# A change to a kernel

A Trainium2 kernel in raw Bass. Each change is traced through the code before it is run; then its result is given, and at the end why.

## The inputs

From the reference program:

~~~python
kernel_name = 'mk_perceiver_d2_seqx_r8_e801e3'
~~~

The reference program's inputs, by name, type and shape:

~~~text
x: float32 [1, 64, 128]
ctx_1024: float32 [1, 6272, 128]
L0_xattn_W: float32 [128, 128]
L0_xattn_b: float32 [128]
L0_attn_Wq: float32 [128, 128]
L0_attn_Wk: float32 [128, 128]
L0_attn_Wv: float32 [128, 128]
L0_attn_Wo: float32 [128, 128]
L0_attn_Wg1: float32 [128, 8]
L0_attn_Wg2: float32 [8, 128]
L0_attn_ln_w: float32 [128]
L0_attn_ln_b: float32 [128]
L0_ffn_attn_mask: bool [512, 512]
L0_ffn_Wg: float32 [128, 16]
L0_ffn_Wq: float32 [16, 128, 64]
L0_ffn_bq: float32 [16, 64]
L0_ffn_Wkv: float32 [16, 128, 128]
L0_ffn_bkv: float32 [16, 128]
L0_ffn_Wo: float32 [16, 64, 128]
L0_ffn_bo: float32 [128]
L0_ffn_ln_g: float32 [128]
L0_ffn_ln_b: float32 [128]
L1_xattn_qkv_w: float32 [384, 128]
L1_xattn_qkv_b: float32 [384]
L1_xattn_sa_out_w: float32 [128, 128]
L1_xattn_sa_out_b: float32 [128]
L1_xattn_in_proj_w: float32 [384, 128]
L1_xattn_in_proj_b: float32 [384]
L1_xattn_mha_out_w: float32 [128, 128]
L1_xattn_mha_out_b: float32 [128]
L1_xattn_lin1_w: float32 [512, 128]
L1_xattn_lin1_b: float32 [512]
L1_xattn_lin2_w: float32 [128, 512]
L1_xattn_lin2_b: float32 [128]
L1_xattn_ln1_g: float32 [128]
L1_xattn_ln1_b: float32 [128]
L1_xattn_ln2_g: float32 [128]
L1_xattn_ln2_b: float32 [128]
L1_xattn_ln3_g: float32 [128]
L1_xattn_ln3_b: float32 [128]
L1_attn_rms_w: float32 [128]
L1_attn_in_W: float32 [128, 512]
L1_attn_in_b: float32 [512]
L1_attn_conv_w: float32 [256, 4]
L1_attn_conv_b: float32 [256]
L1_attn_A_log: float32 [256, 16]
L1_attn_dbc_W: float32 [256, 48]
L1_attn_dbc_b: float32 [48]
L1_attn_dup_W: float32 [16, 256]
L1_attn_dup_b: float32 [256]
L1_attn_out_W: float32 [256, 128]
L1_attn_out_b: float32 [128]
L1_ffn_W_exp: float32 [128, 512]
L1_ffn_b_exp: float32 [512]
L1_ffn_up_weights: float32 [9, 256, 2, 2]
L1_ffn_up_bias: float32 [512]
L1_ffn_down_weights: float32 [9, 256, 2, 2]
L1_ffn_W_con: float32 [512, 128]
L1_ffn_b_con: float32 [128]
L1_ffn_down_bias: float32 [128]
~~~

## The kernel

This version passes the check below. Parts that the changes do not touch are left out, as marked.

~~~python
from contextlib import ExitStack
import numpy as np
import concourse.bass as bass
from concourse import mybir
T = 64
D = 128
M = 6272
TILES = M // D
CHUNK = 4
CHUNKS = -(-TILES // CHUNK)
HALF0 = 25
HALF1 = TILES - HALF0
H0, HD0 = 16, 8
H1, HD1 = 8, 16
PAIRS = H1 // 2
HV = HD1 + 1
CONSTANTS = 7
STEPS1 = PAIRS * CHUNKS
POOL_FROM = 44
LAG = CHUNKS + 3
N = 16
DI = 256
FF = 512
FB = FF // D
STAGES = 9
LO = 5
RING = 4
EPS = 1e-5
RMS_EPS = 1e-6
NORMS = ["x", "x1", "gated", "ffn", "tgt", "t1", "t2", "t3", "rms", "x4", "x5"]
FIRST = [("W0", D), ("ident", D), ("b0", 1), ("swap", D), ("pair_sum", D), ("stack", T), ("W0T", D)]
KV = [("WvT", D)]
MATS = [("Wq", D), ("Wk", D), ("Wv", D), ("Wg1", HD0), ("Wo", D), ("rotT", D), ("cosT", T), ("sinT", T),
# ... lines 34 to 36 left out
LATE = [("lin1T", FF), ("lin1_b", FB), ("lin2T", FB * D), ("rms_w", 1), ("in_W", 2 * DI), ("in_b", 4),
        ("conv_w", 8), ("conv_b", 2), ("A_log", 2 * N), ("dbc_W", 2 * 48), ("dup_b", 2), ("out_W", 2 * D),
        ("up_bias", FB)]
BFLY = [("exp", FF), ("conT", FF)]
PACKS = {"first": FIRST, "kv": KV, "mats": MATS, "late": LATE, "bfly": BFLY}
ROWS = ["b0", "sa_out_b", "mha_out_b", "lin2_b", "out_b", "b_con", "down_bias"]
WIDE = ["ffn_g", "ffn_b", "ln1_g", "ln1_b", "ln2_g", "ln2_b", "ln3_g", "ln3_b"]
SMALL = [("Wg2", D), ("dup_W", 2 * D), ("dt_b", 1), ("bc_b", 1), ("own", N), ("onesB", D), ("onesC", D),
         ("b_exp", 32), ("coef_lo", LO * 2 * 32), ("coef_hi", (STAGES - LO) * 2 * 16)]
def offsets(entries):
    at, out = 0, {}
    for name, width in entries:
        out[name] = (at, at + width)
        at += width
    return out, at
def build(nc, x_in, ctxT_in, ctxN_in, first_in, kv_in, mats_in, late_in, bfly_in, rows_in, wide_in, small_in, coef_in, out):
    f32 = mybir.dt.float32
    ACT = mybir.ActivationFunctionType
    ALU = mybir.AluOpType
    X = mybir.AxisListType.X
    ctx = ExitStack()
    with ctx:
        sems = {}
        def sem(name):
            if name not in sems:
                sems[name] = ctx.enter_context(nc.semaphore(name))
            return sems[name]
        def sb(name, *shape):
            return ctx.enter_context(nc.sbuf_tensor(name, list(shape), f32))
# ... lines 66 to 71 left out
        def of(p, name, lo=0, hi=None):
            a, b = place[p][name]
            return pack[p][:, a + lo:(a + hi if hi is not None else b)]
        def sm(name, rows):
            a, b = small_at[name]
            return small[0:rows, a:b]
        rows = sb("rows", 1, len(ROWS) * D)
        def row(name):
            i = ROWS.index(name)
            return rows[0:1, i * D:(i + 1) * D]
        wide = sb("wide", T, len(WIDE) * D)
        def wd(name):
            i = WIDE.index(name)
            return wide[:, i * D:(i + 1) * D]
        ident = of("first", "ident")
        ctxT = sb("ctxT", D, M)
        V = sb("V", D, TILES * H1 * HV + 16)
        v_parts = V[:, 0:TILES * H1 * HV].rearrange("p (t h d) -> p t h d", h=H1, d=HV)
        scoresA = sb("scoresA", D, M)
        big = sb("big", D, M)
        ctxN = big[:, :].rearrange("p (t c) -> p t c", c=D)
        scores = [scoresA, big]
        pT = sb("pT", D, 3, CHUNK * D)
        coefs = sb("coefs", D, RING, 2, FF)
# ... lines 96 to 98 left out
        LN = len(NORMS)
# ... lines 100 to 102 left out
        def nm(name):
            i = NORMS.index(name)
            return norm[:, i * D:(i + 1) * D]
        def nth(name):
            return sum(n not in ("ffn", "t3") for n in NORMS[:NORMS.index(name) + 1])
        x1, x2, x3, x4, x5, x6 = (sb(f"x{i}", T, D) for i in range(1, 7))
        used = [0]
        def after(_name, parts, *shape):
            n = int(np.prod(shape))
            flat = V[0:parts, used[0]:used[0] + n]
            used[0] += n
            assert used[0] <= M
            if len(shape) == 1:
                return flat
            names = "abc"[:len(shape)]
            return flat.rearrange(f"p ({' '.join(names)}) -> p {' '.join(names)}", **dict(zip(names, shape)))
        xnT = sb("xnT", D, 2, T)
        qWT, cp = sb("qWT", D, T), sb("cp", D, 1)
        cmax, lsum = sb("cmax", D, 8), sb("lsum", D, 8)
        nmax0, nmaxM, w0, l0, wl, rL, fac = (sb(n, D, 1) for n in ("nmax0", "nmaxM", "w0", "l0", "wl", "rL", "fac"))
        o_sc, attT = sb("o_sc", D, D), sb("attT", D, T)
        xn1T = sb("xn1T", D, 2, T)
        tanh_qk, s2, s2cos, s2sin, qk = (sb(n, D, 2, T) for n in ("tanh_qk", "s2", "s2cos", "s2sin", "qk"))
        q_heads = big[:, 0:H0 * T].rearrange("p (h n) -> p h n", h=H0)
        energy = big[:, 2048:2048 + H0 // 2 * T].rearrange("p (h n) -> p h n", h=H0 // 2)
        g1T, tanh_gate = sb("g1T", HD0, T), sb("tanh_gate", T, D)
        v_halves = sb("v_halves", D, 2, T)
        gated, yT = sb("gated", T, D), sb("yT", D, T)
        x2b, tgtT, vT, t1, z6T = sb("x2b", T, D), sb("tgtT", D, T), sb("vT", D, T), sb("t1", T, D), sb("z6T", D, T)
        xg, x_q, q_all = sb("xg", T, D), sb("x_q", T, D), sb("q_all", D, T)
        q_wide = sb("q_wide", D, H1, T)
        qk1 = sb("qk1", D, H1, T)
        cp1 = sb("cp1", D, PAIRS)
        run_max = sb("run_max", D, 2, CHUNK, D)
        tile_max = sb("tile_max", D, D)
        max1, minus1, rl1 = (sb(n, D, PAIRS) for n in ("max1", "minus1", "rl1"))
        shift_cols, shift = sb("shift_cols", D, D), sb("shift", D, 2, D)
        oS, ca, caT = sb("oS", D, 2, D), sb("ca", T, D), sb("caT", D, T)
        t2, z7T, x7g, x7, hT, t3, x3b = after("t2", T, D), after("z7T", D, T), after("x7g", T, D), after("x7", T, D), after("hT", D, FB, T), after("t3", T, D), sb("x3b", T, D)
        hmT = after("hmT", D, T)
        pad = sb("pad", D, 2, T + 3)
        xc, tanh_xc, xs2 = after("xc", D, 2, T), after("tanh_xc", D, 2, T), after("xs2", D, 2, T)
        gT, tanh_g, gs2 = after("gT", D, 2, T), after("tanh_g", D, 2, T), after("gs2", D, 2, T)
        dtT, bcT = after("dtT", N, T), after("bcT", 2 * N, T)
        bc_own = big[0:2 * N, 0:N * T].rearrange("p (n t) -> p n t", n=N)
        z, zneg, ez, lz, zpos, delta, dx = (after(n, D, 2, T) for n in ("z", "zneg", "ez", "lz", "zpos", "delta", "dx"))
        expA = sb("expA", D, 2, N)
        dA, Bx, hs = (ctxT[:, i * 2 * N * T:(i + 1) * 2 * N * T].rearrange("p (b n t) -> p b n t", b=2, n=N) for i in range(3))
        decay = scoresA[:, 0:2 * N * T].rearrange("p (b n t) -> p b n t", b=2, n=N)
        hC = scoresA[:, 2 * N * T:4 * N * T].rearrange("p (b n t) -> p b n t", b=2, n=N)
        c_rows = big[:, N * T:2 * N * T].rearrange("p (n t) -> p n t", n=N)
        y, yg, xr = after("y", D, 2, T), after("yg", D, 2, T), after("xr", T, D)
        x6T, h6T, gl6 = after("x6T", D, T), after("h6T", D, FB, T), after("gl6", D, FB, T)
        hidden = {"up": [of("bfly", "exp"), sb("upB", D, FF)[:]], "dn": [of("bfly", "conT"), sb("dnB", D, FF)[:]]}
        partner = sb("partner", D, FF)
        wup, wdn = hidden["up"][STAGES % 2], after("wdn", D, FB, D)
        b_lo, b_hi = [sm("b_exp", 16), sb("b_lo", 16, 32)[:]], [sb("b_hiA", 32, 16)[:], sb("b_hiB", 32, 16)[:]]
        b_partner = sb("b_partner", 32, 32)
        beff = after("beff", D, FB)
        PS = ctx.enter_context(nc.psum_tensor("PS", [D, 8, 512], f32))
        S_BANKS, T_BANKS, O_BANKS, F_BANKS = (0, 1, 6, 2), (2, 3), (4, 7), (5, 6)
        def width(c):
            return min(CHUNK, TILES - CHUNK * c) * D
        STEPS = [("up", k) for k in range(STAGES)] + [("dn", k) for k in reversed(range(STAGES))]
        def by_pool(n):
            return n >= POOL_FROM and n % 4 == 3
        def shifts(n):
            pool_ = sum(by_pool(i) for i in range(n + 1))
            return n + 1 - pool_, pool_
        def by_tile(ap):
            return ap.rearrange("p (t q) -> p t q", q=D)
        def shift_of(n):
            g, c = divmod(n, CHUNKS)
            return shift[:, g % 2:g % 2 + 1, :].to_broadcast([D, width(c) // D, D])
        def chunk1(n):
            g, c = divmod(n, CHUNKS)
            return scores[g % 2][:, 512 * c:512 * c + width(c)]
        def ctxT_pieces(j):
            a = HALF0 * D
            return (1024 * j, min(1024 * j + 1024, a)), (a + 1024 * j, min(a + 1024 * j + 1024, M))
        def ctxN_pieces(j):
            return (8 * j, min(8 * j + 8, HALF0)), (HALF0 + 8 * j, min(HALF0 + 8 * j + 8, TILES))
        block = ctx.enter_context(nc.Block())
        @block.sync
        def _(sp):
            sp.dma_start(x[:], x_in).then_inc(sem("x_in"), 16)
            sp.dma_start(pack["first"][:], first_in).then_inc(sem("first_in"), 16)
            for j in range(4):
# ... lines 191 to 203 left out
            sp.dma_start(wide[:], wide_in).then_inc(sem("wide_in"), 16)
            sp.dma_start(pack["late"][:], late_in).then_inc(sem("late_in"), 16)
            for i in range(2 * STAGES):
                if i >= RING:
                    sp.wait_ge(sem("coefs_used"), i - RING + 1)
                sp.dma_start(coefs[:, i % RING, :, :].rearrange("p j f -> p (j f)"), coef_in[i:i + 1, :].to_broadcast([D, 2 * FF])).then_inc(sem(f"coefs_in{i % RING}"), 16)
            sp.wait_ge(sem("x6"), 1)
            sp.dma_start(out, x6[:]).then_inc(sem("stored"), 16)
            sp.wait_ge(sem("stored"), 16)
        @block.gpsimd
        def _(pool):
            def rsqrt(name):
                i = NORMS.index(name)
                pool.wait_ge(sem("var_ready"), i + 1)
                pool.tensor_tensor(rstd[:, i:i + 1], var_eps[:, i:i + 1], half_power[:], ALU.pow).then_inc(sem("rstd_ready"), 1)
            steps = [0]
            def link(ins):
                steps[0] += 1
                ins.then_inc(sem("pool_step"), 1)
                pool.wait_ge(sem("pool_step"), steps[0])
            def butterfly(dst, src, t, coef, stride):
                def half(ap, h):
                    return ap.rearrange("p (n h s) -> p n h s", h=2, s=stride)[:, :, h, :]
                for h in range(2):
                    link(pool.tensor_tensor(half(t, h), half(src, 1 - h), half(coef[:, 1, :], h), ALU.mult))
                link(pool.tensor_tensor(dst, src, coef[:, 0, :], ALU.mult))
                link(pool.tensor_tensor(dst, dst, t, ALU.add))
            stages = iter(enumerate(STEPS))
            def stage(n=1):
                for _ in range(n):
                    i, (which, k) = next(stages)
                    bufs, m = hidden[which], i % STAGES
                    pool.wait_ge(sem(f"coefs_in{i % RING}"), 16 * (i // RING + 1))
                    butterfly(bufs[(m + 1) % 2], bufs[m % 2], partner[:], coefs[:, i % RING], 1 << k)
                    pool.sem_inc(sem("coefs_used"), 1)
# ... lines 239 to 255 left out
            rsqrt("tgt")
            rsqrt("t1")
            pool.wait_ge(sem("normed"), nth("t1"))
            link(pool.tensor_tensor(xg[:], nm("t1"), wd("ln1_g"), ALU.mult))
            pool.tensor_tensor(x_q[:], xg[:], wd("ln1_b"), ALU.add).then_inc(sem("x_q"), 1)
            pool.tensor_tensor(x3b[:], x3[:], wd("ln3_b"), ALU.add).then_inc(sem("x3b"), 1)
            stage(2)
            pool.wait_ge(sem("b_hi"), 1)
            hi = sm("coef_hi", 32).rearrange("p (k j f) -> p k j f", k=STAGES - LO, j=2)
            for k in range(STAGES - LO):
                butterfly(b_hi[(k + 1) % 2], b_hi[k % 2], b_partner[:, 0:16], hi[:, k], 1 << k)
            pool.sem_inc(sem("b_up"), 1)
            stage(STAGES - 3)
            pool.sem_inc(sem("up_done"), 1)
            stage(STAGES - 3)
            for m in range(STEPS1):
                if by_pool(m):
                    pool.wait_ge(sem("shift"), m // CHUNKS + 1)
                    pool.wait_ge(sem("s1_out"), m + 1)
                    pool.wait_ge(sem("run_max"), m + 1)
                    t = by_tile(chunk1(m))
                    pool.tensor_tensor(t, t, shift_of(m), ALU.add).then_inc(sem("shifted_pool"), 1)
            stage(1)
            rsqrt("t2")
            pool.wait_ge(sem("normed"), nth("t2"))
            link(pool.tensor_tensor(x7g[:], nm("t2"), wd("ln2_g"), ALU.mult))
            pool.tensor_tensor(x7[:], x7g[:], wd("ln2_b"), ALU.add).then_inc(sem("x7"), 1)
            rsqrt("t3")
            rsqrt("rms")
            rsqrt("x4")
            pool.wait_ge(sem("normed"), nth("x4"))
            pool.tensor_tensor(xr[:], nm("x4"), x4[:], ALU.add).then_inc(sem("xr"), 1)
            stage(2)
            pool.sem_inc(sem("dn_done"), 1)
            pool.wait_ge(sem("delta"), 1)
            pool.wait_ge(sem("expA"), 1)
            pool.tensor_tensor(dA[:, 1], delta[:, 1:2, :].to_broadcast([D, N, T]), expA[:, 1, :].unsqueeze(2).to_broadcast([D, N, T]), ALU.mult).then_inc(sem("dA1"), 1)
            pool.wait_ge(sem("scanned"), 1)
            for h in range(2):
                n = slice(h * N // 2, (h + 1) * N // 2)
                pool.wait_ge(sem("c_rows"), h + 1)
                pool.tensor_tensor(hC[:, 0, n], c_rows[:, n], hs[:, 0, n], ALU.mult).then_inc(sem("hC0"), 1)
            rsqrt("x5")
        @block.scalar
        def _(act):
            A = act.activation
            fills = iter(range(CHUNKS))
            def fill(n=1):
                for _ in range(n):
                    c = next(fills)
                    act.wait_ge(sem("fill"), c + 1)
                    A(v_parts[:, c * CHUNK:c * CHUNK + width(c) // D, :, 0:HD1], PS[:, F_BANKS[c % 2], 0:width(c)].rearrange("p (t h d) -> p t h d", h=H1, d=HD1),
                      ACT.Copy).then_inc(sem("fill_out"), 1)
            act.wait_ge(sem("nmax0"), 1)
            for j in range(7):
                P, w = (D, 512) if j < 6 else (T, D)
                s = scoresA[0:P, 512 * j:512 * j + w]
                A(s, s, ACT.Exp, bias=nmax0[0:P], accum_out=lsum[0:P, j:j + 1]).then_inc(sem("exp0"), 1)
            act.wait_ge(sem("nmaxM"), 1)
            A(w0[:], nmax0[:], ACT.Exp, scale=-1.0, bias=nmaxM[:]).then_inc(sem("w0"), 1)
            fill(2)
            act.wait_ge(sem("qkT"), 1)
            A(tanh_qk[:], PS[:, 0, 0:2 * T].rearrange("p (a n) -> p a n", a=2), ACT.Tanh, scale=0.5).then_inc(sem("tanh_qk"), 1)
            act.wait_ge(sem("g1"), 1)
            A(g1T[:], PS[0:HD0, 1, 0:T], ACT.Copy).then_inc(sem("g1T"), 1)
            act.wait_ge(sem("v0"), 1)
            act.wait_ge(sem("constants"), CONSTANTS)
            for h in range(2):
                P = slice(T * h, T * h + T)
                A(v_halves[P, h, :], PS[P, 2, T * h:T * h + T], ACT.Copy).then_inc(sem("v_halves"), 1)
            act.wait_ge(sem("gate"), 1)
            A(tanh_gate[:], PS[0:T, 7, 256:256 + D], ACT.Tanh, scale=0.5).then_inc(sem("tanh_gate"), 1)
            fill(8)
            act.wait_ge(sem("v1"), 1)
            A(vT[:], PS[:, 1, 0:T], ACT.Identity, bias=of("mats", "sa_bv")).then_inc(sem("vT"), 1)
            fill(3)
            act.wait_ge(sem("late_in"), 16)
            A(expA[:].rearrange("p b n -> p (b n)"), of("late", "A_log"), ACT.Exp).then_inc(sem("expA"), 1)
            act.wait_ge(sem("b_turned"), 1)
            A(b_hi[0], PS[0:32, 7, 384:400], ACT.Copy).then_inc(sem("b_hi"), 1)
            for n in range(STEPS1 + LAG + 1):
                if n < STEPS1:
                    act.wait_ge(sem("s1"), n + 1)
                    if n >= 2 * CHUNKS:
                        act.wait_ge(sem("pv"), n - 2 * CHUNKS + 1)
                    A(chunk1(n), PS[:, S_BANKS[n % 4], 0:width(n % CHUNKS)], ACT.Copy).then_inc(sem("s1_out"), 1)
                if n > LAG:
                    m = n - LAG - 1
                    by_dve, pooled = shifts(m)
                    if by_pool(m):
                        act.wait_ge(sem("shifted_pool"), pooled)
                    else:
                        act.wait_ge(sem("shifted"), by_dve)
                    A(chunk1(m), chunk1(m), ACT.Exp).then_inc(sem("exp1"), 1)
            act.wait_ge(sem("lin1_b"), 1)
            for b in (2, 3):
                A(hT[:, b, :], PS[:, 1, T * (b - 2):T * (b - 1)], ACT.Relu, bias=of("late", "lin1_b", b, b + 1)).then_inc(sem("h_act"), 1)
            act.wait_ge(sem("gate1"), 1)
            for b in range(2):
                A(gT[:, b, :], PS[:, 1, T * b:T * b + T], ACT.Identity, bias=of("late", "in_b", 2 + b, 3 + b)).then_inc(sem("gT"), 1)
            act.wait_ge(sem("gT"), 2)
            A(tanh_g[:], gT[:], ACT.Tanh, scale=0.5).then_inc(sem("tanh_g"), 1)
            act.wait_ge(sem("xc"), 1)
            A(tanh_xc[:], xc[:], ACT.Tanh, scale=0.5).then_inc(sem("tanh_xc"), 1)
            act.wait_ge(sem("dt_low"), 1)
            A(dtT[:], PS[0:N, 2, 0:T], ACT.Identity, scale=0.5, bias=sm("dt_b", N)).then_inc(sem("dtT"), 1)
            act.preload_act_table_set("natural_log_exp_and_others")
            act.wait_ge(sem("zneg"), 1)
            A(ez[:], zneg[:], ACT.Exp).then_inc(sem("ez"), 1)
            act.wait_ge(sem("ez"), 1)
            A(lz[:], ez[:], ACT.Ln, bias=1.0).then_inc(sem("lz"), 1)
            for b in range(2):
                act.wait_ge(sem(f"dA{b}"), 1)
                A(decay[:, b, :, 1:T], dA[:, b, :, 1:T], ACT.Exp, scale=-1.0).then_inc(sem("decay"), 1)
            for h in range(2):
                act.wait_ge(sem("c_wide"), h + 1)
                A(c_rows[:, h * N // 2:(h + 1) * N // 2, :], PS[:, 2 + h, :].rearrange("p (n t) -> p n t", t=T), ACT.Copy).then_inc(sem("c_rows"), 1)
            act.wait_ge(sem("dn_turned"), 1)
            A(wdn[:, :, :], PS[:, 7, :].rearrange("p (b c) -> p b c", b=FB), ACT.Copy).then_inc(sem("wdn"), 1)
            act.preload_act_table(ACT.Gelu)
            act.wait_ge(sem("beff"), 1)
            act.wait_ge(sem("h6"), 1)
            for b in range(FB):
                A(gl6[:, b, :], PS[:, 0, T * b:T * b + T], ACT.Gelu, bias=beff[:, b:b + 1]).then_inc(sem("gelu"), 1)
        @block.vector
        def _(dve):
            steps = [0]
            def link(ins):
                steps[0] += 1
                ins.then_inc(sem("dve_step"), 1)
                dve.wait_ge(sem("dve_step"), steps[0])
            def variance(name, src, scale=1.0, eps=EPS):
                i = NORMS.index(name)
                link(dve.bn_stats(stats[:, 6 * i:6 * i + 6], src))
                link(dve.bn_aggr(mv[:, 2 * i:2 * i + 2], stats[:, 6 * i:6 * i + 6]))
                dve.tensor_scalar(var_eps[:, i:i + 1], mv[:, 2 * i + 1:2 * i + 2], scale, eps, ALU.mult, ALU.add).then_inc(sem("var_ready"), 1)
            def normalise(name, src, mean_of=None):
                i, m = NORMS.index(name), NORMS.index(mean_of or name)
                dve.wait_ge(sem("rstd_ready"), i + 1)
                dve.tensor_scalar(nm(name), src, mv[:, 2 * m:2 * m + 1], rstd[:, i:i + 1], ALU.subtract, ALU.mult).then_inc(sem("normed"), 1)
            def layer_norm(name, src):
                variance(name, src)
                normalise(name, src)
            def norm_onto(name, dst, src, gain, base):
                i = NORMS.index(name)
                link(dve.scalar_tensor_tensor(nm(name), src, mv[:, 2 * i:2 * i + 1], gain, ALU.subtract, ALU.mult))
                dve.wait_ge(sem("rstd_ready"), i + 1)
                link(dve.scalar_tensor_tensor(dst, nm(name), rstd[:, i:i + 1], base, ALU.mult, ALU.add))
            dve.memset(v_parts[:, :, :, HD1:HV], 1.0).then_inc(sem("constants"), 1)
# ... lines 405 to 412 left out
            dve.wait_ge(sem("norm_turned"), 1)
            dve.tensor_copy(xnT[:], PS[:, 7, 0:T].unsqueeze(1).to_broadcast([D, 2, T])).then_inc(sem("norm_columns"), 1)
            dve.wait_ge(sem("qW"), 1)
            dve.tensor_copy(qWT[:], PS[:, 7, 64:64 + T]).then_inc(sem("qWT"), 1)
            link(dve.tensor_copy(cp[:], PS[:, 7, 128:129]))
            for j in range(7):
                P, w = (D, 512) if j < 6 else (T, D)
                dve.wait_ge(sem("s0"), j + 1)
                dve.tensor_scalar(scoresA[0:P, 512 * j:512 * j + w], PS[0:P, S_BANKS[j % 2], 0:w], cp[0:P], None,
# ... lines 422 to 427 left out
            for c in range(7):
                w = 512 if c < 6 else D
                dve.wait_ge(sem("turned0"), c + 1)
                if c >= 3:
# ... lines 432 to 448 left out
            dve.wait_ge(sem("norm_turned"), 2)
            dve.tensor_copy(xn1T[:], PS[:, 4, 0:T].unsqueeze(1).to_broadcast([D, 2, T])).then_inc(sem("norm_columns"), 1)
            dve.wait_ge(sem("tanh_qk"), 1)
            dve.scalar_tensor_tensor(s2[:], tanh_qk[:], 1.0, PS[:, 0, 0:2 * T].rearrange("p (a n) -> p a n", a=2), ALU.add, ALU.mult).then_inc(sem("s2"), 1)
            dve.wait_ge(sem("s2"), 1)
            link(dve.tensor_tensor(s2cos[:], s2[:], of("mats", "cosT").unsqueeze(1).to_broadcast([D, 2, T]), ALU.mult))
            dve.wait_ge(sem("rotated"), 1)
            link(dve.tensor_tensor(s2sin[:], PS[:, 3, 0:2 * T].rearrange("p (a n) -> p a n", a=2), of("mats", "sinT").unsqueeze(1).to_broadcast([D, 2, T]), ALU.mult))
            link(dve.tensor_tensor(qk[:], s2cos[:], s2sin[:], ALU.add))
            for h in range(2):
                dve.tensor_tensor(q_heads[:, 8 * h:8 * h + 8, :], qk[:, 0:1, :].to_broadcast([D, 8, T]),
                                  of("mats", "head", 8 * h, 8 * h + 8).unsqueeze(2).to_broadcast([D, 8, T]), ALU.mult).then_inc(sem("q_heads"), 1)
            dve.wait_ge(sem("energy"), 1)
            dve.tensor_tensor(energy[:, :, :], PS[:, 0, :].rearrange("p (h n) -> p h n", h=8),
                              of("mats", "causal").unsqueeze(1).to_broadcast([D, 8, T]), ALU.mult).then_inc(sem("masked"), 1)
            dve.wait_ge(sem("tanh_gate"), 1)
            dve.wait_ge(sem("lin_att"), 1)
# ... lines 466 to 487 left out
            link(dve.tensor_scalar(q_all[:], PS[:, 4, 256:256 + T], of("mats", "bq"), None, ALU.add))
            dve.tensor_tensor(q_wide[:, 2:H1, :], q_all[:].unsqueeze(1).to_broadcast([D, H1 - 2, T]),
                              of("mats", "head1", 2, H1).unsqueeze(2).to_broadcast([D, H1 - 2, T]), ALU.mult).then_inc(sem("q_wide"), 1)
            def queries(h):
                dve.wait_ge(sem("qk1"), h + 1)
                cols = slice(0, 2) if h == 0 else slice(2, H1)
                dve.tensor_copy(qk1[:, cols, :], PS[:, 2 + h, 0:(2 if h == 0 else 6) * T].rearrange("p (h n) -> p h n", n=T)).then_inc(sem("qk1_out"), 1)
                dve.tensor_copy(cp1[:, 0:1] if h == 0 else cp1[:, 1:PAIRS], PS[:, 2 + h, 480:481] if h == 0 else PS[:, 2 + h, 481:484]).then_inc(sem("cp1"), 1)
            queries(0)
            dve.wait_ge(sem("cp1"), 1)
            for n in range(STEPS1 + LAG + 6):
# ... lines 499 to 504 left out
                if 1 <= n <= STEPS1:
# ... lines 506 to 508 left out
                    if c == 0:
                        dve.tensor_copy(m, s).then_inc(sem("run_max"), 1)
                    else:
                        dve.wait_ge(sem("run_max"), n - 1)
                        dve.tensor_tensor(m, m, s, ALU.max).then_inc(sem("run_max"), 1)
# ... lines 514 to 519 left out
                if c == 0 and 1 <= g <= PAIRS:
                    dve.wait_ge(sem("max_turned"), g)
                    link(dve.tensor_reduce(max1[:, g - 1:g], PS[:, 3, 0:D], X, ALU.max))
                    link(dve.tensor_scalar(minus1[:, g - 1:g], max1[:, g - 1:g], cp1[:, g - 1:g], -1.0, ALU.add, ALU.mult))
                    dve.tensor_scalar(shift_cols[:], minus1[:, g - 1:g].to_broadcast([D, D]), cp1[:, g - 1:g], None, ALU.add).then_inc(sem("shift_cols"), 1)
                if c == 1 and 1 <= g <= PAIRS:
                    dve.wait_ge(sem("shift_rows"), g)
                    dve.tensor_copy(shift[:, (g - 1) % 2, :], PS[:, 3, D:2 * D]).then_inc(sem("shift"), 1)
                done, late = divmod(n - LAG - CHUNKS - 2, CHUNKS)
                if 0 <= done < PAIRS and late == 1:
                    dve.wait_ge(sem("pv"), (done + 1) * CHUNKS)
                    dve.tensor_copy(oS[:, done % 2, :], PS[:, O_BANKS[done % 2], 0:D]).then_inc(sem("oS"), 1)
                if 0 <= done < PAIRS and late == 3:
                    dve.wait_ge(sem("heads"), done + 1)
                    link(dve.reciprocal(rl1[:, done:done + 1], PS[:, 5, HD1:HV]))
                    for p in range(2):
                        P = slice(T * p, T * p + T)
# ... lines 537 to 545 left out
            dve.wait_ge(sem("b_columns"), 1)
            dve.tensor_tensor(beff[:], PS[:, 6, 0:FB], of("late", "up_bias"), ALU.add).then_inc(sem("beff"), 1)
            dve.wait_ge(sem("norm_turned"), 6)
            dve.tensor_scalar(z7T[:], PS[:, 2, 0:T], of("mats", "ln2_g"), of("mats", "ln2_b"), ALU.mult, ALU.add).then_inc(sem("norm_columns"), 1)
            dve.wait_ge(sem("lin1_a"), 1)
            for b in (0, 1):
                dve.tensor_scalar(hT[:, b, :], PS[:, 0, T * b:T * b + T], of("late", "lin1_b", b, b + 1), 0.0, ALU.add, ALU.max).then_inc(sem("h_dve"), 1)
            dve.wait_ge(sem("ff"), 1)
            dve.wait_ge(sem("x7"), 1)
# ... lines 555 to 563 left out
            dve.wait_ge(sem("rmsT"), 1)
            dve.tensor_scalar(hmT[:], PS[:, 2, 256:256 + T], of("late", "rms_w"), None, ALU.mult).then_inc(sem("hmT"), 1)
            dve.wait_ge(sem("x_in1"), 1)
            dve.wait_ge(sem("constants"), CONSTANTS)
            for b in range(2):
                dve.tensor_scalar(pad[:, b, 3:3 + T], PS[:, 0, T * b:T * b + T], of("late", "in_b", b, b + 1), None, ALU.add).then_inc(sem("pad"), 1)
            dve.wait_ge(sem("pad"), 2)
            for k in range(4):
                for b in range(2):
                    w = of("late", "conv_w", 4 * b + k, 4 * b + k + 1)
                    if k == 0:
                        ins = dve.tensor_scalar(xc[:, b, :], pad[:, b, 0:T], w, of("late", "conv_b", b, b + 1), ALU.mult, ALU.add)
                    else:
                        ins = dve.scalar_tensor_tensor(xc[:, b, :], pad[:, b, k:k + T], w, xc[:, b, :], ALU.mult, ALU.add)
                    ins.then_inc(sem("taps"), 1)
                dve.wait_ge(sem("taps"), 2 * k + 2)
            dve.sem_inc(sem("xc"), 1)
            dve.wait_ge(sem("tanh_g"), 1)
            dve.scalar_tensor_tensor(gs2[:], tanh_g[:], 1.0, gT[:], ALU.add, ALU.mult).then_inc(sem("gs2"), 1)
            dve.wait_ge(sem("tanh_xc"), 1)
            dve.scalar_tensor_tensor(xs2[:], tanh_xc[:], 1.0, xc[:], ALU.add, ALU.mult).then_inc(sem("xs2"), 1)
            dve.memset(decay[:, :, :, 0:1], 0.0).then_inc(sem("decay_zero"), 1)
            dve.wait_ge(sem("bc"), 1)
            link(dve.tensor_scalar(bcT[:], PS[0:2 * N, 3, 0:T], 0.5, sm("bc_b", 2 * N), ALU.mult, ALU.add))
            def bc_half(h):
                n = slice(h * N // 2, (h + 1) * N // 2)
                dve.tensor_tensor(bc_own[:, n, :], bcT[:].unsqueeze(1).to_broadcast([2 * N, N // 2, T]),
                                  sm("own", 2 * N)[:, n].unsqueeze(2).to_broadcast([2 * N, N // 2, T]), ALU.mult).then_inc(sem("bc_own"), 1)
            bc_half(0)
            dve.wait_ge(sem("dt"), 1)
            for b in range(2):
                dve.tensor_scalar(z[:, b, :], PS[:, 4, T * b:T * b + T], of("late", "dup_b", b, b + 1), None, ALU.add).then_inc(sem("z"), 1)
            dve.wait_ge(sem("z"), 2)
            dve.scalar_tensor_tensor(zneg[:], z[:], -1.0, z[:], ALU.mult, ALU.min).then_inc(sem("zneg"), 1)
            bc_half(1)
            link(dve.tensor_scalar(zpos[:], z[:], 0.0, None, ALU.max))
            dve.wait_ge(sem("xs2"), 1)
            dve.wait_ge(sem("lz"), 1)
            dve.tensor_tensor(delta[:], zpos[:], lz[:], ALU.add).then_inc(sem("delta"), 1)
            dve.wait_ge(sem("delta"), 1)
            dve.wait_ge(sem("expA"), 1)
            dve.tensor_tensor(dA[:, 0], delta[:, 0:1, :].to_broadcast([D, N, T]), expA[:, 0, :].unsqueeze(2).to_broadcast([D, N, T]), ALU.mult).then_inc(sem("dA0"), 1)
            link(dve.scalar_tensor_tensor(dx[:], delta[:], 0.5, xs2[:], ALU.mult, ALU.mult))
            dve.wait_ge(sem("b_wide"), 2)
            dve.wait_ge(sem("decay_zero"), 1)
            for b in range(2):
                link(dve.tensor_tensor(Bx[:, b], PS[:, 0:2, :].rearrange("p k (n t) -> p (k n) t", t=T), dx[:, b:b + 1, :].to_broadcast([D, N, T]), ALU.mult))
                dve.wait_ge(sem("decay"), b + 1)
                flat = [a[:, b].rearrange("p n t -> p (n t)") for a in (hs, decay, Bx)]
                dve.tensor_tensor_scan(flat[0], flat[1], flat[2], 0.0, ALU.mult, ALU.add).then_inc(sem("scanned"), 1)
            dve.wait_ge(sem("gs2"), 1)
            for b in range(2):
                if b == 0:
                    dve.wait_ge(sem("hC0"), 2)
                else:
                    dve.wait_ge(sem("scanned"), 2)
                    dve.wait_ge(sem("c_rows"), 2)
                    link(dve.tensor_tensor(hC[:, b], c_rows, hs[:, b], ALU.mult))
                link(dve.reduce_sum(y[:, b, :], hC[:, b].rearrange("p n t -> p t n"), X))
                dve.scalar_tensor_tensor(yg[:, b, :], y[:, b, :], 0.5, gs2[:, b, :], ALU.mult, ALU.mult).then_inc(sem("yg"), 1)
            dve.wait_ge(sem("ssm"), 1)
            dve.wait_ge(sem("xr"), 1)
            link(dve.tensor_tensor(x5[:], PS[0:T, 4, 256:256 + D], xr[:], ALU.add))
            layer_norm("x5", x5[:])
            dve.wait_ge(sem("norm_turned"), 7)
            dve.tensor_copy(x6T[:], PS[:, 1, 0:T]).then_inc(sem("norm_columns"), 1)
            dve.wait_ge(sem("ff6"), 1)
            dve.tensor_tensor(x6[:], PS[0:T, 2, 128:128 + D], x5[:], ALU.add).then_inc(sem("x6"), 1)
        @block.tensor
        def _(pe):
            mm = pe.matmul
            def turn(out_, in_):
                return pe.transpose(out_, in_, ident[0:T, 0:T])
            fills = iter(range(CHUNKS))
            def fill(n=1):
                for _ in range(n):
                    c = next(fills)
                    if c >= 2:
                        pe.wait_ge(sem("fill_out"), c - 1)
                    if c == 0:
                        pe.wait_ge(sem("kv_in"), 16)
                        for j in range(4):
                            pe.wait_ge(sem(f"ctxT_in{j}"), 32 if j < 3 else 16)
                    for t in range(width(c) // D):
                        tile = CHUNK * c + t
                        ins = mm(PS[:, F_BANKS[c % 2], D * t:D * t + D], ctxT[:, D * tile:D * tile + D], of("kv", "WvT"), start=True, stop=True)
                    ins.then_inc(sem("fill"), 1)
            pe.wait_ge(sem("first_in"), 16)
            pe.wait_ge(sem("normed"), nth("x"))
# ... lines 653 to 657 left out
            for j in range(7):
                pe.wait_ge(sem(f"ctxT_in{j // 2}"), 32 if j < 6 else 16)
                if j >= 2:
                    pe.wait_ge(sem("s0_out"), j - 1)
                bank = PS[:, S_BANKS[j % 2], :]
                if j < 6:
                    a = HALF0 * D + 512 * j
                    mm(bank[0:T, :], qWT[:], ctxT[:, 512 * j:512 * j + 512], start=True, stop=True)
                    mm(bank[T:D, :], qWT[:], ctxT[:, a:a + 512], start=True, stop=True).then_inc(sem("s0"), 1)
                else:
                    mm(bank[0:T, 0:D], qWT[:], ctxT[:, 512 * j:512 * j + D], start=True, stop=True).then_inc(sem("s0"), 1)
            pe.wait_ge(sem("nmax0"), 1)
            mm(PS[:, 7, 130:131], of("first", "swap"), nmax0[:], start=True, stop=True).then_inc(sem("nmax_other"), 1)
            pe.wait_ge(sem("constants"), CONSTANTS)
            for c in range(8):
# ... lines 673 to 679 left out
                if c >= 1:
                    pe.wait_ge(sem("pT0"), c)
                    j = (c - 1) // 2
                    pe.wait_ge(sem(f"ctxN_in{j}"), 32 if j < 3 else 16)
                    for t in range(CHUNK * (c - 1), min(CHUNK * c, HALF0)):
                        w = pT[:, (c - 1) % 3, (t % CHUNK) * D:(t % CHUNK + 1) * D]
# ... lines 686 to 694 left out
            pe.wait_ge(sem("ones_ready"), 1)
            mm(PS[0:T, 3, 256:256 + D], ones[:], row("b0"), start=True, stop=False)
            pe.wait_ge(sem("attT"), 1)
            mm(PS[0:T, 3, 256:256 + D], attT[:], of("first", "W0T"), start=False, stop=True).then_inc(sem("xattn"), 1)
            fill(2)
            pe.wait_ge(sem("mats_in"), 16)
# ... lines 701 to 734 left out
            mm(PS[:, 1, 0:T], of("mats", "saWvT"), tgtT[:], start=True, stop=True).then_inc(sem("v1"), 1)
            mm(PS[0:T, 2, 128:128 + D], ones[:], row("sa_out_b"), start=True, stop=False)
            pe.wait_ge(sem("vT"), 1)
            mm(PS[0:T, 2, 128:128 + D], vT[:], of("mats", "sa_outT"), start=False, stop=True).then_inc(sem("sa"), 1)
            fill(3)
            pe.wait_ge(sem("normed"), nth("t1"))
# ... lines 741 to 748 left out
            def score(n):
                g, c = divmod(n, CHUNKS)
                if n == 3:
                    pe.wait_ge(sem("cp1"), 1)
                if n == CHUNKS:
                    pe.wait_ge(sem("qk1_out"), 2)
                if n >= 4:
                    pe.wait_ge(sem("s1_out"), n - 3)
                for t in range(width(c) // D):
                    a = 512 * c + D * t
                    ins = mm(PS[:, S_BANKS[n % 4], D * t:D * t + D], ctxT[:, a:a + D], qk1[:, 2 * g:2 * g + 2, :].rearrange("p a n -> p (a n)"), start=True, stop=True)
                ins.then_inc(sem("s1"), 1)
            def apply_weights(n):
                g, c = divmod(n, CHUNKS)
                pe.wait_ge(sem("exp1"), n + 1)
                if g >= 2 and c == 0:
                    pe.wait_ge(sem("oS"), g - 1)
                for p in range(2):
                    for t in range(width(c) // D):
                        tile = CHUNK * c + t
                        a = (tile * H1 + 2 * g + p) * HV
                        ins = mm(PS[32 * t:32 * t + 32, O_BANKS[g % 2], T * p:T * p + T], V[:, a:a + 32], chunk1(n)[:, D * t + T * p:D * t + T * p + T],
                                 start=(c == 0 and p == 0), stop=(p == 1 and tile + CHUNK >= TILES))
                ins.then_inc(sem("pv"), 1)
# ... lines 773 to 776 left out
            for n in range(STEPS1 + LAG + 6):
# ... lines 778 to 793 left out
                if c == 1 and 1 <= g <= PAIRS:
                    pe.wait_ge(sem("shift_cols"), g)
                    mm(PS[:, 3, D:2 * D], shift_cols[:], ident, start=True, stop=True).then_inc(sem("shift_rows"), 1)
                done, late = divmod(n - LAG - CHUNKS - 2, CHUNKS)
                if 0 <= done < PAIRS and late == 2:
                    pe.wait_ge(sem("oS"), done + 1)
                    if done:
# ... lines 801 to 803 left out
            turn(PS[:, 0, 0:T], ca[:]).then_inc(sem("caT"), 1)
            mm(PS[0:T, 1, 256:256 + D], ones[:], row("mha_out_b"), start=True, stop=False)
            pe.wait_ge(sem("caT_out"), 1)
            mm(PS[0:T, 1, 256:256 + D], caT[:], of("mats", "mha_outT"), start=False, stop=True).then_inc(sem("mha"), 1)
            pe.wait_ge(sem("b_up"), 1)
            b_up = b_hi[(STAGES - LO) % 2]
# ... lines 810 to 816 left out
            for b in (2, 3, 0, 1):
                ins = mm(PS[:, b // 2, T * (b % 2):T * (b % 2) + T], of("late", "lin1T", D * b, D * b + D), z7T[:], start=True, stop=True)
                if b % 2:
                    ins.then_inc(sem("lin1_b" if b == 3 else "lin1_a"), 1)
            mm(PS[0:T, 2, 128:128 + D], ones[:], row("lin2_b"), start=True, stop=False)
            pe.wait_ge(sem("h_act"), 2)
            pe.wait_ge(sem("h_dve"), 2)
            for b in range(FB):
                ins = mm(PS[0:T, 2, 128:128 + D], hT[:, b, :], of("late", "lin2T", D * b, D * b + D), start=False, stop=(b == FB - 1))
            ins.then_inc(sem("ff"), 1)
            pe.wait_ge(sem("normed"), nth("rms"))
            turn(PS[:, 2, 256:256 + T], nm("rms")).then_inc(sem("rmsT"), 1)
            pe.wait_ge(sem("hmT"), 1)
            for b in range(4):
                ins = mm(PS[:, b // 2, T * (b % 2):T * (b % 2) + T], of("late", "in_W", D * b, D * b + D), hmT[:], start=True, stop=True)
                if b % 2:
                    ins.then_inc(sem("x_in1" if b == 1 else "gate1"), 1)
            pe.wait_ge(sem("xs2"), 1)
            dbc = of("late", "dbc_W").rearrange("p (b j) -> p b j", b=2)
            for b in range(2):
                ins = mm(PS[0:N, 2, 0:T], dbc[:, b, 0:N], xs2[:, b, :], start=(b == 0), stop=(b == 1))
            ins.then_inc(sem("dt_low"), 1)
            for b in range(2):
                ins = mm(PS[0:2 * N, 3, 0:T], dbc[:, b, N:3 * N], xs2[:, b, :], start=(b == 0), stop=(b == 1))
            ins.then_inc(sem("bc"), 1)
            pe.wait_ge(sem("dtT"), 1)
            for b in range(2):
                ins = mm(PS[:, 4, T * b:T * b + T], sm("dup_W", N)[:, D * b:D * b + D], dtT[:], start=True, stop=True)
            ins.then_inc(sem("dt"), 1)
            own = bc_own.rearrange("p n t -> p (n t)")
            for name, bank, done in (("onesB", 0, "b_wide"), ("onesC", 2, "c_wide")):
                for h in range(2):
                    pe.wait_ge(sem("bc_own"), h + 1 if bank == 0 else 2)
                    mm(PS[:, bank + h, :], sm(name, 2 * N), own[:, 512 * h:512 * h + 512], start=True, stop=True).then_inc(sem(done), 1)
            pe.wait_ge(sem("dn_done"), 1)
            for b in range(FB):
                ins = pe.transpose(PS[:, 7, D * b:D * b + D], hidden["dn"][STAGES % 2][:, D * b:D * b + D], ident)
            ins.then_inc(sem("dn_turned"), 1)
            pe.wait_ge(sem("z"), 2)
            mm(PS[0:T, 4, 256:256 + D], ones[:], row("out_b"), start=True, stop=False)
            for b in range(2):
                pe.wait_ge(sem("yg"), b + 1)
                ins = mm(PS[0:T, 4, 256:256 + D], yg[:, b, :], of("late", "out_W", D * b, D * b + D), start=False, stop=(b == 1))
            ins.then_inc(sem("ssm"), 1)
            pe.wait_ge(sem("normed"), nth("x5"))
            turn(PS[:, 1, 0:T], nm("x5")).then_inc(sem("norm_turned"), 1)
            mm(PS[0:T, 2, 128:128 + D], ones[:], row("b_con"), start=True, stop=False)
            mm(PS[0:T, 2, 128:128 + D], ones[:], row("down_bias"), start=False, stop=False)
            pe.wait_ge(sem("up_done"), 1)
            pe.wait_ge(sem("norm_columns"), 7)
            for b in range(FB):
                ins = mm(PS[:, 0, T * b:T * b + T], wup[:, D * b:D * b + D], x6T[:], start=True, stop=True)
            ins.then_inc(sem("h6"), 1)
            pe.wait_ge(sem("wdn"), 1)
            for b in range(FB):
                pe.wait_ge(sem("gelu"), b + 1)
                ins = mm(PS[0:T, 2, 128:128 + D], gl6[:, b, :], wdn[:, b, :], start=False, stop=(b == FB - 1))
            ins.then_inc(sem("ff6"), 1)
def shape_constants():
    eye = np.eye(D, dtype=np.float32)
    c = {"ident": eye, "swap": np.roll(eye, T, axis=0)}
    c["pair_sum"] = np.tile(np.eye(T, dtype=np.float32), (2, 2))
    c["stack"] = np.tile(np.eye(T, dtype=np.float32), (2, 1))
    inv = 1.0 / np.float32(10000.0) ** (np.arange(0, HD0, 2, dtype=np.float32) / np.float32(HD0))
    ang = np.arange(T, dtype=np.float32)[:, None] * inv[None, :].astype(np.float32)
    c["cosT"] = np.tile(np.cos(ang).T, (2 * H0, 1))
    c["sinT"] = np.tile(np.sin(ang).T, (2 * H0, 1))
    rot = np.zeros((D, D), np.float32)
    for i in range(D):
        rot[i, i + 4 if i % 8 < 4 else i - 4] = -1.0 if i % 8 < 4 else 1.0
    c["rotT"] = rot.T
    r = np.arange(D)
    c["head"] = (r[:, None] // HD0 == np.arange(H0)[None, :]).astype(np.float32)
    c["causal"] = (r[:, None] % T <= np.arange(T)[None, :]).astype(np.float32) * np.float32(0.125)
    c["head1"] = (r[:, None] // HD1 == np.arange(H1)[None, :]).astype(np.float32) * np.float32(HD1 ** -0.5)
    c["sumsel"] = np.tile(np.eye(32, dtype=np.float32), (4, 1))
    n = np.arange(2 * N)
    c["own"] = (n[:, None] % N == np.arange(N)[None, :]).astype(np.float32)
    c["onesB"] = np.repeat((n[:, None] < N).astype(np.float32), D, axis=1)
    c["onesC"] = np.repeat((n[:, None] >= N).astype(np.float32), D, axis=1)
    return c
def stage_weights(w, turned):
    f = np.arange(FF)
    out = np.empty((STAGES, 2, FF), w.dtype)
    for k in range(STAGES):
        s = 1 << k
        pair, second = (f // (2 * s)) * s + f % s, (f // s) % 2
        out[k, 0] = w[k, pair, second, second]
        i, j = (1 - second, second) if turned else (second, 1 - second)
        out[k, 1] = w[k, pair, i, j]
    return out
def kernel(**inputs):
# ... lines 909 to 912 left out
    def col(v):
        return v.reshape(-1, D).T
    def blocks(w):
        return w.reshape(-1, D, w.shape[1]).transpose(1, 0, 2).reshape(D, -1)
    in_proj, in_proj_b = a["L1_xattn_in_proj_w"], a["L1_xattn_in_proj_b"]
    up_w, dn_w = stage_weights(a["L1_ffn_up_weights"], False), stage_weights(a["L1_ffn_down_weights"], True)
    coef_lo = up_w[:LO].reshape(LO, 2, 16, 32).transpose(2, 0, 1, 3).reshape(16, -1)
    coef_hi = up_w[LO:].reshape(STAGES - LO, 2, 16, 32).transpose(3, 0, 1, 2).reshape(32, -1)
    conv = a["L1_attn_conv_w"]
    values = dict(c)
    values.update({
# ... lines 924 to 933 left out
        "conv_w": blocks(conv), "conv_b": col(a["L1_attn_conv_b"]), "A_log": blocks(a["L1_attn_A_log"]),
        "dbc_W": blocks(a["L1_attn_dbc_W"]), "dup_b": col(a["L1_attn_dup_b"]), "out_W": blocks(a["L1_attn_out_W"]),
        "up_bias": col(a["L1_ffn_up_bias"]),
        "exp": a["L1_ffn_W_exp"], "conT": a["L1_ffn_W_con"].T,
# ... lines 938 to 956 left out
    }
    nc = bacc.Bacc("TRN2", target_bir_lowering=False, num_devices=1)
    arrays = {k: np.ascontiguousarray(v) for k, v in arrays.items()}
    aps = {k: nc.dram_tensor(k, v.shape, mybir.dt.from_np(v.dtype), kind="ExternalInput").ap() for k, v in arrays.items()}
    out = nc.dram_tensor("out", (T, D), mybir.dt.float32, kind="ExternalOutput").ap()
# ... lines 962 to 965 left out
~~~

## The check

Each version is built for the chip and then run in the instruction-level simulator with its race detector on. The run must end, and the outputs must be finite and agree with the reference within bounds. A version can fail by a data race, a semaphore race, a deadlock, NaN or inf, wrong values, a read of memory that it has not written, or a refusal by the build. The simulator fills memory that was never written with NaN and refuses most reads of bytes that still belong to an earlier tile.

## Change 1, to the kernel above

~~~diff
--- before.py
+++ after.py
@@ -150,6 +150,7 @@
         dA, Bx, hs = (ctxT[:, i * 2 * N * T:(i + 1) * 2 * N * T].rearrange("p (b n t) -> p b n t", b=2, n=N) for i in range(3))
         decay = scoresA[:, 0:2 * N * T].rearrange("p (b n t) -> p b n t", b=2, n=N)
         hC = scoresA[:, 2 * N * T:4 * N * T].rearrange("p (b n t) -> p b n t", b=2, n=N)
+        b_rows = big[:, 2 * N * T:3 * N * T].rearrange("p (n t) -> p n t", n=N)
         c_rows = big[:, N * T:2 * N * T].rearrange("p (n t) -> p n t", n=N)
         y, yg, xr = after("y", D, 2, T), after("yg", D, 2, T), after("xr", T, D)
         x6T, h6T, gl6 = after("x6T", D, T), after("h6T", D, FB, T), after("gl6", D, FB, T)
@@ -290,6 +291,11 @@
             pool.wait_ge(sem("delta"), 1)
             pool.wait_ge(sem("expA"), 1)
             pool.tensor_tensor(dA[:, 1], delta[:, 1:2, :].to_broadcast([D, N, T]), expA[:, 1, :].unsqueeze(2).to_broadcast([D, N, T]), ALU.mult).then_inc(sem("dA1"), 1)
+            pool.wait_ge(sem("dx"), 1)
+            for h in range(2):
+                n = slice(h * N // 2, (h + 1) * N // 2)
+                pool.wait_ge(sem("b_rows"), h + 1)
+                pool.tensor_tensor(Bx[:, 1, n], b_rows[:, n], dx[:, 1:2, :].to_broadcast([D, N // 2, T]), ALU.mult).then_inc(sem("Bx1"), 1)
             pool.wait_ge(sem("scanned"), 1)
             for h in range(2):
                 n = slice(h * N // 2, (h + 1) * N // 2)
@@ -364,6 +370,9 @@
             A(ez[:], zneg[:], ACT.Exp).then_inc(sem("ez"), 1)
             act.wait_ge(sem("ez"), 1)
             A(lz[:], ez[:], ACT.Ln, bias=1.0).then_inc(sem("lz"), 1)
+            for h in range(2):
+                act.wait_ge(sem("b_wide"), h + 1)
+                A(b_rows[:, h * N // 2:(h + 1) * N // 2, :], PS[:, h, :].rearrange("p (n t) -> p n t", t=T), ACT.Copy).then_inc(sem("b_rows"), 1)
             for b in range(2):
                 act.wait_ge(sem(f"dA{b}"), 1)
                 A(decay[:, b, :, 1:T], dA[:, b, :, 1:T], ACT.Exp, scale=-1.0).then_inc(sem("decay"), 1)
@@ -603,16 +612,20 @@
             dve.wait_ge(sem("delta"), 1)
             dve.wait_ge(sem("expA"), 1)
             dve.tensor_tensor(dA[:, 0], delta[:, 0:1, :].to_broadcast([D, N, T]), expA[:, 0, :].unsqueeze(2).to_broadcast([D, N, T]), ALU.mult).then_inc(sem("dA0"), 1)
-            link(dve.scalar_tensor_tensor(dx[:], delta[:], 0.5, xs2[:], ALU.mult, ALU.mult))
+            dve.scalar_tensor_tensor(dx[:], delta[:], 0.5, xs2[:], ALU.mult, ALU.mult).then_inc(sem("dx"), 1)
+            dve.wait_ge(sem("dx"), 1)
             dve.wait_ge(sem("b_wide"), 2)
             dve.wait_ge(sem("decay_zero"), 1)
             for b in range(2):
-                link(dve.tensor_tensor(Bx[:, b], PS[:, 0:2, :].rearrange("p k (n t) -> p (k n) t", t=T), dx[:, b:b + 1, :].to_broadcast([D, N, T]), ALU.mult))
+                if b == 1:
+                    dve.wait_ge(sem("Bx1"), 2)
+                else:
+                    link(dve.tensor_tensor(Bx[:, b], PS[:, 0:2, :].rearrange("p k (n t) -> p (k n) t", t=T), dx[:, b:b + 1, :].to_broadcast([D, N, T]), ALU.mult))
                 dve.wait_ge(sem("decay"), b + 1)
                 flat = [a[:, b].rearrange("p n t -> p (n t)") for a in (hs, decay, Bx)]
                 dve.tensor_tensor_scan(flat[0], flat[1], flat[2], 0.0, ALU.mult, ALU.add).then_inc(sem("scanned"), 1)
             dve.wait_ge(sem("gs2"), 1)
-            for b in range(2):
+            for b in (1, 0):
                 if b == 0:
                     dve.wait_ge(sem("hC0"), 2)
                 else:
@@ -854,9 +867,9 @@
             ins.then_inc(sem("dn_turned"), 1)
             pe.wait_ge(sem("z"), 2)
             mm(PS[0:T, 4, 256:256 + D], ones[:], row("out_b"), start=True, stop=False)
-            for b in range(2):
-                pe.wait_ge(sem("yg"), b + 1)
-                ins = mm(PS[0:T, 4, 256:256 + D], yg[:, b, :], of("late", "out_W", D * b, D * b + D), start=False, stop=(b == 1))
+            for b in (1, 0):
+                pe.wait_ge(sem("yg"), 2 - b)
+                ins = mm(PS[0:T, 4, 256:256 + D], yg[:, b, :], of("late", "out_W", D * b, D * b + D), start=False, stop=(b == 0))
             ins.then_inc(sem("ssm"), 1)
             pe.wait_ge(sem("normed"), nth("x5"))
             turn(PS[:, 1, 0:T], nm("x5")).then_inc(sem("norm_turned"), 1)
~~~

### Trace

1. The hunks, in order.
 - `b_rows` is a new view, `big[:, 2048:3072]` as [128, 16, 64].
 - Pool gains a wait on `dx`, two waits on `b_rows`, and two products into `Bx[:, 1, n]`, each incrementing `Bx1`.
 - ACT gains two copies from PSUM banks 0 and 1 into `b_rows`, after waits on `b_wide`.
 - DVE turns the link on `dx` into a named semaphore, drops its own `Bx[:, 1]` product in favour of `wait_ge(sem("Bx1"), 2)`, and runs the output loop as (1, 0).
 - PE runs the `out_W` accumulation as (1, 0), waiting on `yg` at 2 - b, with stop at b == 0.

2. Place and layout of `b_rows`. N * T = 1024, so `bc_own` is columns 0..1023 on 32 partitions, `c_rows` is 1024..2047 and `b_rows` is 2048..3071 of 6272. No overlap among the three. Earlier tenants of 2048..3071 are `ctxN`, `energy` (2048..2559) and the score chunks of odd g. The last chunk readers are the `apply_weights` matmuls. Can ACT write before they finish? ACT waits `b_wide`, incremented by PE matmuls issued after them; the Trainium skill states that matmuls complete in program order. ACT's own exponentials and the Pool and DVE shifts on those chunks precede the `exp1` waits on PE. The old bytes are therefore dead.

3. ACT copies. For h = 0, `PS[:, 0, :]` is 512 columns, viewed as 8 x 64, into `b_rows[:, 0:8, :]`; for h = 1, bank 1 goes into rows 8..15. The onesB matmuls put `own[:, 512*h:512*h+512]` into bank h, and `own` is (n t), so bank h holds n = 8h..8h+7. That matches the old DVE view `(k n) t`. Source and destination are both fp32, and ACT may read PSUM.

4. Pool products. h = 0 takes n = 0..7 after `b_rows` 1; h = 1 takes n = 8..15 after `b_rows` 2. Operands are `b_rows` (big), `dx` (a slice of V) and `Bx` (ctxT), all SBUF, so the rule that GpSimd has no PSUM access is kept. `dx[:, 1:2, :]` broadcasts to [128, 8, 64], the same shape as `Bx[:, 1, n]`. `dx` is complete, because its increment sits on the producing instruction and Pool waits for 1. Old ctxT readers on PE ended long before: `delta`, and hence `dx`, depends on PE's `dt`, issued after the scores. Each write is ordered.

5. Could the new waits close a cycle? ACT issues `lz`, then waits `b_wide` 1 and 2.
 - PE's `b_wide` needs `dt` to have been issued and `bc_own` 1 then 2. DVE does `bc_half(0)` before the `dt` wait and `bc_half(1)` just after `zneg`, before its `lz` wait. PE therefore reaches `b_wide` 2 without any later ACT work.
 - DVE gets `lz`, then makes `delta`, `dA0`, `dx` and `Bx[:, 0]`, and waits `decay` 1, which ACT issues after the `b_rows` copies and `dA0`.
 - Pool makes `dA1`, waits `dx` 1, `b_rows` 1 and 2, and issues both products. None needs `scanned`.
 - DVE then scans b = 0 (`scanned` 1), waits `Bx1` 2 and `decay` 2, and scans b = 1. ACT gets `dA1` before Pool's new waits, so `decay` 2 arrives.
 - Pool proceeds to `scanned` 1 and `c_rows` for `hC0`. ACT's `c_rows` copies follow both decays and need only PE's `c_wide`.
 The chain ends with no cycle.

6. Reordered output loop. For b = 1 first, DVE waits `scanned` 2 and `c_rows` 2, makes `hC[:, 1]`, reduces, and raises `yg` to 1. For b = 0 it waits `hC0` 2 and raises `yg` to 2. On PE, b = 1 waits 2 - 1 = 1 and b = 0 waits 2, each with its own `out_W` block. Does the accumulation stay one group? The `out_b` matmul has start=True and both products start=False, with stop on the last issued, b == 0. The sum is the same apart from rounding.
 The pre-existing `hC` reduce reads b = 0 data by Pool after `hC0` 2, so nothing there moved out of protection.

7. Same-engine dependencies on DVE. The old `link` made DVE wait for `dx`; the replacement increments `dx` and waits `dx` 1 at once, so `Bx[:, 0]` reads finished data. Removing the b = 1 link leaves `Bx1` 2 before the scan; each Pool increment signals writes landed. The `link` counter counts its own calls, so fewer links shift no constant. Every semaphore that gained a waiter (`b_wide`) still has one incrementing engine.

8. Banks 0 and 1 are now read by two engines. ACT reads them for `b_rows`; DVE reads `PS[:, 0:2, :]` for `Bx[:, 0]` after `b_wide` 2, with no wait on `b_rows`. Is this pair ordered? No: DVE's next dependence on ACT past `lz` is `decay`, after the product. It is a read against a read, so no value can be torn by memory order. The Trainium skill's PSUM page, however, says ACT and DVE reads of one bank and quadrant at the same time raise `PSUM_COLLISION`.
 In time: after `lz`, DVE first runs `delta` (128 elements), `dA0` (1024 elements, roughly 1.2 µs at one per cycle) and `dx`, while ACT has only two copies of 512 elements, roughly 0.6 µs each. When `b_wide` 2 has landed early, ACT is done first; if the fp32 matmuls make `b_wide` 2 late, DVE and ACT can start on bank 1 together. PE work on h = 1 starts after `bc_half(1)`, before `zpos` and `delta`, so DVE's product most likely comes after the copies, though no semaphore guarantees it. Whether the check treats concurrent reads as a conflict is not settled by the printed lines. This remains the open risk.

9. Later writers of banks 0 and 1. `turn(PS[:, 1, 0:T], nm("x5"))` waits `normed`, which follows `x5`, `ssm`, both `yg`, `scanned` 2, `Bx1` 2 and so both `b_rows` copies. The `h6` matmuls into bank 0 come later still. Those overwrites are ordered.

10. Weighing. Values, shapes, waits and liveness all close. The riskiest new write, ACT into `big`, is closed by `act.wait_ge(sem("b_wide"), h + 1)`; Pool's product is closed by `pool.wait_ge(sem("b_rows"), h + 1)`. The only fault candidate is the unordered double read of banks 0 and 1, a possible B that rests on read-read being counted and on overlap. The forecast is a pass, with that reservation.

Verdict before the run: it passes the check (chance of passing: 66 in 100).

### Result

The version failed with a data race.

~~~text
PsumBankConflict: PSUM bank conflict (core 0): DVE READ(PS) and the earlier Activation READ(PS) both use PSUM bank 0, partitions 0-31, and nothing orders them: the earlier instruction is Activation instruction #143 and engine DVE is only synchronized with Activation instructions through #142.
Prior Instruction I-737 : ACT Activation wait:S[b_wide]>=1 out=[dt.float32@big_set+2048:[[6272, 128], [1, 512]]] in=[dt.float32@PS_set:[[4096, 128], [1, 512]], 0, 1, 0] func=ActivationFunctionType.Copy  update:S[b_rows]++1
Current Instruction I-1334 : DVE TensorTensor wait:S[decay_zero]>=1 out=[dt.float32@ctxT_set+2048:[[6272, 128], [1, 1024]]] in=[dt.float32@PS_set:[[4096, 128], [1, 1024]], dt.float32@V_set+2560:[[6680, 128], [0, 16], [1, 64]]] op=AluOpType.mult  update:S[dve_step]++1
~~~

## Trying a fix

Step 8 found this. The Activation read (I-737, `update:S[b_rows]++1`) is ACT instruction #143, and the DVE read (I-1334, `update:S[dve_step]++1`) knows ACT only through #142. The repair can hold DVE's `Bx[:, 0]` product behind both copies, since it reads banks 0 and 1.

~~~diff
--- before.py
+++ after.py
@@ -617,4 +617,5 @@
             dve.wait_ge(sem("b_wide"), 2)
             dve.wait_ge(sem("decay_zero"), 1)
+            dve.wait_ge(sem("b_rows"), 2)
             for b in range(2):
                 if b == 1:
~~~

`b_rows` at 2 orders both ACT copies before DVE's product over banks 0 and 1. The new risk is a cycle, but the copies need only `lz` and `b_wide` 2, whose `bc_own` increments DVE issues earlier; neither needs `Bx` or a scan. The semaphore has one incrementing engine and stops at 2. The remaining risk is a fault in the reordered output loop that this stop hid; the printed waits there close. Chance of passing: 92 in 100.

The patched version passed the check.

The run confirms that `dve.wait_ge(sem("b_rows"), 2)` orders the two readers and closes no cycle; the patched version was not run on a chip. The patch cures the fault. It gives up only the freedom of the `Bx[:, 0]` product to run beside the copies; every part of the change stays. Ordering both ACT copies after that product would separate the readers too, but would hold back Pool's `Bx[:, 1]` products.

## Why change 1 failed

The deciding rule is the Trainium skill's PSUM page: two engines on one bank and quadrant at once collide, reads against reads included. The check applies it to unordered pairs, whatever their timing. Before the change only DVE read these results of the `onesB` matmuls.

On a chip, reads that overlap raise `PSUM_COLLISION` and, by that page, mostly return wrong data for colliding readers. Whether these two would overlap in time is not run, so harm is possible but not certain.

The trace in hindsight. Step 8 found the exact pair, the missing order and the page's rule, then set it aside: "Whether the check treats concurrent reads as a conflict is not settled by the printed lines." The check names a data race, and the page counts read against read, so the missing order should have decided the forecast. Step 8 instead leaned on estimated durations, which order nothing. Step 10 kept the pair only as a reservation, though its "Values, shapes, waits and liveness all close" does not hold for the waits: no wait orders this pair.

The `delta`, `dA0` and `dx` that step 8 counts only delay DVE; none waits for the copies. Its "no value can be torn by memory order" also sits badly with the page's report that colliding readers mostly get wrong data. Walking DVE's waits between `lz` and the `Bx[:, 0]` product (`delta`, `expA`, `dx`, `b_wide`, `decay_zero`) shows that none can cover a `b_rows` copy.

Step 8's "DVE and ACT can start on bank 1 together" is wrong about DVE, whose product over `PS[:, 0:2, :]` starts in bank 0. Step 5's walk for a cycle holds, and it carries over to the patched version, because the copies need neither `Bx` nor a scan.

To carry over. When a change gives a PSUM bank and quadrant a reader on a second engine, look for a wait, or a chain of waits, that puts one reader's completion before the other's start; a shared wait on the producing matmul, or an estimate of durations, does not order them, and reads count against reads.
